# A change to a kernel

A Trainium2 kernel in raw Bass. Each change is traced through the code before it is run; then its result is given, and at the end why.

## The inputs

From the reference program:

~~~python
kernel_name = 'mk_early_fusion_d1_tok_img1024_r4_a6e3a4'
~~~

The reference program's inputs, by name, type and shape:

~~~text
x: float32 [32, 3, 96, 96]
txt: float32 [32, 77, 256]
L0_tok_W: float32 [256, 768]
L0_tok_b: float32 [256]
L0_tok_cls_token: float32 [1, 1, 256]
L0_tok_pos_enc: float32 [1, 37, 256]
L0_attn_Wq: float32 [256, 1024]
L0_attn_Wk: float32 [256, 1024]
L0_attn_Wv: float32 [256, 1024]
L0_attn_Wo: float32 [1024, 256]
L0_ffn_router_w: float32 [256, 8]
L0_ffn_router_b: float32 [8]
L0_ffn_w1: float32 [8, 256, 1024]
L0_ffn_b1: float32 [8, 1024]
L0_ffn_w2: float32 [8, 1024, 256]
L0_ffn_b2: float32 [8, 256]
~~~

## The kernel

This version passes the check below. Parts that the changes do not touch are left out, as marked.

~~~python
from contextlib import ExitStack
import concourse.bass as bass
from concourse import mybir
F32 = mybir.dt.float32
F32R = mybir.dt.float32r
BF16 = mybir.dt.bfloat16
I32 = mybir.dt.int32
ALU = mybir.AluOpType
ACT = mybir.ActivationFunctionType
AX = mybir.AxisListType
B, CH, IMG = 32, 3, 96
PX = 16
# ... lines 13 to 16 left out
D = 256
H, DK = 16, 64
HD = H * DK
E, HID = 8, 1024
# ... lines 21 to 26 left out
GB = 4
G = B // GB
GT = GB * T
KC = D // 128
HP = H // 2
PAIRS = HP * GB // 2
SH, JJ = 8, 2
JS = CH * JJ
# ... lines 35 to 37 left out
GATE0, ID = D, D + E
CT = CAP // T
MC = HID // 128
# ... lines 41 to 46 left out
LAST = G - 1
UNITS = G + 1
ROUTE_PARTS = [(2, 5, 5, 6, 5, 5)] * LAST + [(2, 4, 5, 6, 3, 4), (2, 4, 5, 6, 2, 4)]
CONSTS, SMALL = 9, 32
CLS = NP
assert CAP == CT * T and GT <= 512 and IMG == NPS * PX and SH * JJ == PX and SH * PX == 128
def build(nc, x, txt, tokW, tok_b, cls_token, pos_enc, Wq, Wk, Wv, Wo,
          router_w, router_b, w1, b1, w2, b2, out, slots):
    ctx = ExitStack()
    with ctx:
# ... lines 57 to 59 left out
        used = [base_addr]
        def place(name, shape, dt=F32):
# ... lines 62 to 64 left out
            t = nc.alloc_sbuf_tensor_at(name, shape, dt, offset=used[0])
            used[0] += -(-size // 32) * 32
            return t
        ident = place("ident", [128, 128])
        b1T = place("b1T", [128, E * MC])
        stage_a = place("stage_a", [128, 2048])
        x2T_at = used[0] - 4 * 2048
        stage_b = place("stage_b", [128, 2048])
        shared = used[0]
# ... lines 74 to 82 left out
        wo_hi = place("wo_hi", [128, HP, D], F32R)
        wo_lo = place("wo_lo", [128, HP, D], F32R)
        embW = place("embW", [128, JS, D])
        pix_at = used[0]
# ... lines 87 to 89 left out
        base = place("base", [NP + 1, D])
        hraw = place("hraw", [T, GB, D])
        xn = place("xn", [T, GB, D])
        h2 = place("h2", [T, GB, D])
        xT_hi = place("xT_hi", [128, KC, GT], F32R)
        xT_lo = place("xT_lo", [128, KC, GT], F32R)
        qk = place("qk", [128, 2, 2, GT])
        qT, kT = qk[:, 0], qk[:, 1]
        first_raw = [nc.alloc_sbuf_tensor_at(f"first_raw{g}", [FIRST, PX * IMG], F32, offset=o) for g, o in enumerate((used[0], pix_at))]
        first_pix = [nc.alloc_sbuf_tensor_at(f"first_pix{g}", [FIRST, 2, NPS, 128], F32, offset=o + 4 * PX * IMG) for g, o in enumerate((used[0], pix_at))]
        vv = place("vv", [T, GB, HD])
        tok_turned = nc.alloc_sbuf_tensor_at("tok_turned", [128, KC, JS, 128], F32, offset=used[0])
        first_W = nc.alloc_sbuf_tensor_at("first_W", [128, JS, D], F32, offset=used[0] + 4 * KC * JS * 128)
        sm = place("sm", [T, 2, 4, T])
        pr = place("pr", [T, 4, 4, T])
        pT = place("pT", [T, 2, 4, T])
        oT_at = used[0]
        oT_hi = place("oT_hi", [128, HP, GT], F32R)
        oT_lo = place("oT_lo", [128, HP, GT], F32R)
        oT_end = used[0]
        x2T = nc.alloc_sbuf_tensor_at("x2T", [128, KC, GT], F32, offset=x2T_at)
        hx = [place("hx0", [T, GB, D]), nc.alloc_sbuf_tensor_at("hx1", [T, GB, D], F32, offset=x2T_at + 4 * KC * GT)]
# ... lines 112 to 137 left out
        before = place("before", [T, GB + 1, E], BF16)
        po_ = place("po_", [T, TOPK, GB, E])
        ps_ = place("ps_", [T, TOPK, GB])
        sl0 = place("sl0", [T, TOPK, GB])
        over = place("over", [T, TOPK, GB])
        slot = place("slot", [T, TOPK, GB], I32)
        slot_last = place("slot_last", [T, TOPK, GB], I32)
        tokid = place("tokid", [T, GB])
        tokfix = place("tokfix", [T, GB])
        attention_end = used[0]
        used[0] = oT_at
        tok_raw = place("tok_raw", [128, KC, CH * PX * PX])
        b1_raw = place("b1_raw", [E * MC, 128])
        stage_c = place("stage_c", [128, 2048])
        stage_d = place("stage_d", [128, 2048])
        brow = place("brow", [NP + 1, D])
        fill = nc.alloc_sbuf_tensor_at("fill", [T, CT, ROW], F32, offset=x2T_at + 4 * 2048)
        assert used[0] <= oT_end and attention_end <= nc.sbuf_usable_end
        used[0] = shared
        w1_hi = place("w1_hi", [128, KC, HID], F32R)
        w1_lo = place("w1_lo", [128, KC, HID], F32R)
        w2_hi = [place(f"w2_hi{i}", [128, MC, D], F32R) for i in range(2)]
        w2_lo = [place(f"w2_lo{i}", [128, MC, D], F32R) for i in range(2)]
        b2b = place("b2b", [T, E, D])
        hid_hi = place("hid_hi", [128, MC, CAP], F32R)
        hid_lo = place("hid_lo", [128, MC, CAP], F32R)
# ... lines 164 to 169 left out
        ysum = place("ysum", [T, CT, D])
        yout = place("yout", [T, CT, D])
        assert used[0] <= nc.sbuf_usable_end, used[0]
# ... lines 173 to 181 left out
        tokW_in, b1_in, small_in = sem("tokW_in"), sem("b1_in"), sem("small_in")
        wv_in, wq_in, wk_in, wo_in = (sem(f"w{n}_in") for n in ("v", "q", "k", "o"))
        wv_hi, wq_hi, wk_hi, wo_hi_done = (sem(f"w{n}_hi") for n in ("v", "q", "k", "o"))
        wv_lo, wq_lo, wk_lo, wo_lo_done = (sem(f"w{n}_lo") for n in ("v", "q", "k", "o"))
        pix_in, text_in = sem("pix_in"), sem("text_in")
# ... lines 187 to 190 left out
        filled = sem("filled")
        act_drained, dve_drained = sem("act_drained"), sem("dve_drained")
# ... lines 193 to 203 left out
        w1_hi_done, w1_lo_done, w2_hi_done, w2_lo_done = (sem(n) for n in ("w1_hi_done", "w1_lo_done", "w2_hi_done", "w2_lo_done"))
        w1_in, w2_in = sem("w1_in"), sem("w2_in")
        e_filled, gelu_done, hid_hi_done, hid_done = (sem(n) for n in ("e_filled", "gelu_done", "hid_hi_done", "hid_done"))
        xs_hi, xs_done, y_done, gated, added = (sem(n) for n in ("xs_hi", "xs_done", "y_done", "gated", "added"))
# ... lines 208 to 215 stand in the diff
        ROUTE_LAST = [{14: (0,), 15: (1, 2)}, {12: (0,), 13: (1, 2), 14: (3, 4)}]
        AT_C = 2
        AT_DISPATCH = 4
        FIRST_HALF, SECOND_HALF = LAST, LAST + 1
# ... lines 220 to 222 left out
        def packed_units(g, i):
            return 2 * (g - 2) + i + 1
# ... lines 225 to 228 left out
        def unit_slice(v):
            return slice(unit_images(v)[0], unit_images(v)[-1] + 1)
# ... lines 231 to 236 left out
        def pair_at(m):
            f, n = divmod(m, PAIRS)
            return (f, n // 2, 2 * (n % 2)) if f < LAST else (f, n % HP, 2 * (n // HP))
        def qk_jobs(N):
            g, n = divmod(N, PAIRS)
            name, c = ("Q", HP * g + (n + 2) // 2) if n % 2 == 0 else ("K", HP * g + (n + 3) // 2)
            u = N + 3 - PAIRS * LAST
            if N >= 0 and c < HP * LAST:
                return [(name, c)]
            return [("QK", u)] if u in range(PAIRS) else []
        def last_cols(u):
            return u // 2 % 2, slice(u % 2 * 2 * T, (u % 2 + 1) * 2 * T)
        def value_jobs(g, n):
            if n == 0 and g > 0:
                return [(g, 3)]
            if g + 1 < G:
                return {14: [(g + 1, 0)], 15: [(g + 1, 1), (g + 1, 2)]}.get(n, [])
# ... lines 254 to 259 stand in the diff
                if n == AT_M and g + 2 < G:
                    jobs.append(("M", g + 2, "d"))
                if n == logits_at(g) == AT_X:
                    jobs.append(("L", g - 1, "d"))
                jobs += [(name, c, {"K": "a", "Q": "d", "QK": "ad"[c % 2]}[name]) for name, c in qk_jobs(PAIRS * g + n)]
                jobs += [("V", 2 * GB * f + 2 * b, "a") for f, b in value_jobs(g, n)]
                if n - AT_V2 in range(GB):
                    jobs.append(("V", 2 * GB * g + 2 * (n - AT_V2) + 1, "d"))
                if n == AT_E and g + 1 < G:
                    jobs += [("E", 2 * (g + 1) + i, "d") for i in range(2)]
                if n == AT_Y and g > 0:
                    jobs += [("Y", KC * (g - 1), "a"), ("Y", KC * (g - 1) + 1, "d")]
                if n == logits_at(g) == AT_L and g > 0:
                    jobs.append(("L", g - 1, "d"))
                if n - AT_O in range(2) and g > 0:
                    jobs.append(("O", 2 * (g - 1) + n - AT_O, "d"))
                if n == AT_C and g > 1:
                    jobs.append(("C", g - 2, "d"))
            if g == LAST and n - AT_HALF_O in range(2):
                jobs.append(("O", 2 * LAST + n - AT_HALF_O, "d"))
            if g == LAST and n == PAIRS - 1:
                jobs.append(("C", LAST - 1, "d"))
            return jobs
# ... lines 283 to 290 stand in the diff
        JOBS += [("Y", KC * FIRST_HALF, "a"), ("Y", KC * FIRST_HALF + 1, "d"), ("O", 2 * LAST + 2, "d"), ("L", FIRST_HALF, "d"), ("O", 2 * LAST + 3, "d"),
                 ("Y", KC * SECOND_HALF, "a"), ("Y", KC * SECOND_HALF + 1, "d"), ("C", FIRST_HALF, "d"), ("L", SECOND_HALF, "d"), ("C", SECOND_HALF, "d")]
        JOB_AT = {job[:2]: i for i, job in enumerate(JOBS)}
        def count(jobs, engine=None):
            return sum(1 for j in jobs if engine is None or engine in j[2])
        def job_bank(name, k):
            return bank[JOB_AT[name, k] % len(bank)]
        def job_filled(name, k):
            return JOB_AT[name, k] + 1
        def drained_by(name, k, engine):
            return count(JOBS[:JOB_AT[name, k] + 1], engine)
        def emptied(i):
            sems = {"a": act_drained, "d": dve_drained}
            return [(sems[e], count(JOBS[:i + 1], e)) for e in JOBS[i][2]]
# ... lines 305 to 309 left out
        NF, NX = 2 * MC, len(XJOBS)
# ... lines 311 to 327 left out
        STEPS = PAIRS * G
        def steps():
            for N in range(STEPS + LAG_O):
# ... lines 331 to 338 left out
        def patches(src, p, i, q, at):
            dst = tok[q, :, 2 * i:2 * i + 2].rearrange("p j b c n -> p j (b c n)")
            return dst, src[p, :].rearrange("p (t w) -> p w t", w=PX)[:, at:at + JJ]
# ... lines 342 to 347 stand in the diff
        def first_tokens(h):
            return tok[:, :, :, :, :].rearrange("p j b c n -> p (j b c n)")[:, h * CH * GB * NP:(h + 1) * CH * GB * NP]
        def turned_tokens(g, h, c):
            return (first_tokens(h)[:, c * GB * NP:(c + 1) * GB * NP].rearrange("p (b n m) -> p b n m", b=GB, m=NPS),
                    job_bank("P0", 2 * g + h)[:, 0:FIRST * NPS].rearrange("p (m b c n) -> p c b n m", m=NPS, b=GB, c=CH)[:, c])
        def attention_over(eng):
            eng.wait_ge(dispatched, 16 * TOPK * B)
            eng.wait_ge(out_set, 48 * G)
        @block.sync
        def _(sp):
            def rows_of_images(b):
                return x[b:b + 2].rearrange("b c (n r) w -> r (b c n) w", r=PX)
            def load_pixels(g, i):
                if (g, i) == (2, 0):
                    sp.wait_ge(filled, job_filled("P0", 3))
                else:
                    sp.wait_ge(packed, packed_units(g, i) - 1)
                src = rows_of_images(GB * g + 2 * i)
                for h in range(SH):
                    dst = pix[PX * h:PX * (h + 1), :].rearrange("r (n w) -> r n w", w=IMG)
                    sp.dma_start(dst[:, :, 0:IMG - JJ * h], src[:, :, JJ * h:IMG]).then_inc(pix_in, 16)
            def load_text(g):
                sp.dma_start(hraw[CLS + 1:T, :, :], txt[bass.ts(g, GB)].rearrange("b t d -> t b d")).then_inc(text_in, 16)
            def set_out(g):
                images = out[bass.ts(g, GT), :].rearrange("(b t) d -> t b d", t=T)
                sp.dma_start(images[1:1 + NP], h2[0:NP, :, :]).then_inc(out_set, 16)
                sp.dma_start(images[0:1], h2[CLS:CLS + 1, :, :]).then_inc(out_set, 16)
                sp.dma_start(images[1 + NP:T], h2[CLS + 1:T, :, :]).then_inc(out_set, 16)
            def load_first(g):
                sp.dma_start(first_raw[g][:, :], x[GB * g:GB * g + GB].rearrange("b c (n r) w -> (b c n) (r w)", r=PX)).then_inc(first_in[g], 16)
            load_first(0)
            sp.dma_start(tok_raw[:, :, :], tokW.rearrange("(c p) f -> p c f", p=128)).then_inc(tokW_in, 16)
            sp.wait_ge(tokW_in, 16)
            for h in range(2):
                images = slice(2 * h, 2 * h + 2)
                sp.dma_start(hraw[CLS + 1:T, images, :], txt[images].rearrange("b t d -> t b d")).then_inc(first_text[h], 16)
            sp.wait_ge(wv_in, 16)
            sp.dma_start(stage_c[:, :].rearrange("p (c n) -> p c n", c=KC), Wk.rearrange("(c p) n -> p c n", p=128)).then_inc(wk_in, 16)
            sp.dma_start(stage_b[:, :].rearrange("p (c n) -> p c n", c=KC), Wq.rearrange("(c p) n -> p c n", p=128)).then_inc(wq_in, 16)
            load_first(1)
            sp.dma_start(stage_d[:, :].rearrange("p (c n) -> p c n", c=HP), Wo.rearrange("(c p) n -> p c n", p=128)).then_inc(wo_in, 16)
            sp.dma_start(b1_raw[:, :], b1.rearrange("e (m p) -> (e m) p", p=128)).then_inc(b1_in, 16)
            sp.dma_start(router_sb[:, :, :], router_w.rearrange("(c p) e -> p c e", p=128)).then_inc(small_in, 16)
# ... lines 391 to 396 stand in the diff
                sp.dma_start(out[B * T:B * T + CAP, :].rearrange("(p t) r -> p t r", p=T), fill[:, :, 0:D]).then_inc(slots_cleared, 16)
            for g in range(G):
                if g + 1 < G:
                    sp.wait_ge(hx_done, 2 * g + 2)
                    load_text(g + 1)
                if g + 2 < G:
# ... lines 403 to 405 left out
                if g > 0:
                    wait_all(sp, drained("O", 2 * g - 1))
                    set_out(g - 1)
                if g + 3 < G:
                    load_pixels(g + 3, 0)
            wait_all(sp, drained("O", 2 * LAST + GB - 1))
            set_out(LAST)
            sp.wait_ge(wv_lo, 2)
            sp.wait_ge(wq_lo, 2)
            sp.wait_ge(slots_cleared, 16 * (E + 1))
            def load_w1(e):
                sp.dma_start(stage_a[:, :].rearrange("p (c n) -> p c n", c=KC), w1[bass.ds(e, 1)].rearrange("e (c p) n -> p (e c) n", p=128)).then_inc(w1_in, 16)
            def load_w2(e):
                sp.dma_start(stage_b[:, :].rearrange("p (c n) -> p c n", c=MC), w2[bass.ds(e, 1)].rearrange("e (c p) n -> p (e c) n", p=128)).then_inc(w2_in, 16)
            def load_slots(e):
                rows_of = slots[e * CAP:(e + 1) * CAP, :].rearrange("(p t) r -> p t r", p=T)
                for part, (t0, nt) in enumerate(SLOT_PARTS):
                    sp.dma_start(xs[e % 2][:, t0:t0 + nt, :], rows_of[:, t0:t0 + nt, :]).then_inc(slots_in[e % 2][part], 16)
            sp.wait_ge(filled, job_filled("L", SECOND_HALF))
            load_w1(0)
            load_w2(0)
            attention_over(sp)
            load_slots(0)
            load_slots(1)
            sp.dma_start(b2b[:, :, :], b2.rearrange("(o e) d -> o e d", o=1).broadcast_to([T, E, D])).then_inc(b2_in, 16)
            for e in range(1, E):
                sp.wait_ge(w1_lo_done, 4 * e)
                load_w1(e)
                sp.wait_ge(w2_lo_done, 4 * e)
                load_w2(e)
                if e + 1 < E:
                    sp.wait_ge(meta_done, 2 * e)
                    sp.wait_ge(xs_done, NX * e)
                    load_slots(e + 1)
            sp.wait_ge(added, 16 * CT * E)
        @block.gpsimd
        def _(pool):
            def after(*waits):
                wait_all(pool, waits)
            pool.memset(ident[:, :], 0.0).then_inc(ident_zero, 1)
            pool.memset(embT[:, :, :, NP:NP + 1], 0.0).then_inc(ident_zero, 1)
            pool.wait_ge(ident_zero, 2)
            pool.affine_select(out=ident[:, :], in_=ident[:, :], compare_op=ALU.not_equal, fill=1.0, base=0,
# ... lines 449 to 451 left out
            pool.dma_start(brow[0:NP, :], tok_b.rearrange("(o d) -> o d", o=1).broadcast_to([NP, D])).then_inc(base_in, 16)
# ... lines 453 to 457 left out
            def rstd(k, vareps, done, ve, out_t, images=slice(0, GB)):
# ... lines 459 to 501 left out
            pool.wait_ge(wq_lo, 2)
# ... lines 503 to 546 left out
        def _(act):
            act.wait_ge(ident_done, 1)
            act.activation(rs[0:1, 0, 0:1], ident[0:1, 0:1], ACT.Copy).then_inc(table_in, 1)
            def drain(name, k, dst, src):
                act.wait_ge(filled, job_filled(name, k))
                act.activation(dst, src, ACT.Copy).then_inc(act_drained, 1)
            def drain_x(g):
                for k in range(KC):
                    drain("X", KC * g + k, xT_hi[:, k, :], job_bank("X", KC * g + k)[:, 0:GT])
            def drain_k(c):
                drain("K", c, kT[:, c % 2, :], job_bank("K", c)[:, 0:GT])
            def drain_qk(u):
                i, cols = last_cols(u)
                drain("QK", u, qk[:, :, i, cols], job_bank("QK", u)[:, 0:GT].rearrange("p (w t) -> p w t", w=2))
            def drain_v(g, b):
                drain("V", 2 * GB * g + 2 * b, vv[:, b, 0:512], job_bank("V", 2 * GB * g + 2 * b)[0:T, :])
            def drain_y(v):
                tokens = slice(unit_images(v)[0] * T, (unit_images(v)[-1] + 1) * T)
                drain("Y", KC * v, x2T[:, 0, tokens], job_bank("Y", KC * v)[:, tokens])
            def drain_weights(name, k, dst):
                drain(name, k, dst[:, 2 * k:2 * k + 2, :], job_bank(name, k)[:, :].rearrange("p (j d) -> p j d", j=2))
            def pack_first(g, h):
                act.activation(*first_patches(g, h), ACT.Copy).then_inc(first_packed[h], 1)
            def drain_patches(g, h):
                act.wait_ge(filled, job_filled("P0", 2 * g + h))
# ... lines 572 to 574 left out
            def pack(g, i):
                act.wait_ge(pix_in, 16 * SH * packed_units(g, i))
                act.wait_ge(filled, job_filled("M", g - 1))
                dst, src = patches(pix, slice(0, 128), i, slice(0, 128), 0)
                act.activation(dst, src, ACT.Copy).then_inc(packed, 1)
            def split_high(dst, stage, arrived, done):
                act.wait_ge(arrived, 16)
                act.activation(dst, stage, ACT.Copy).then_inc(done, 1)
            def split_columns(at, half, stage, arrived, done):
                c = slice(half * 512, half * 512 + 512)
                split_high(wqkv_hi[:, :, at + half * 512:at + half * 512 + 512], stage[:, :].rearrange("p (c n) -> p c n", c=KC)[:, :, c], arrived, done)
            def drain_first_x(h):
                for k in range(KC):
                    drain("X0", KC * h + k, xT_hi[:, k, 2 * h * T:(2 * h + 2) * T], job_bank("X0", KC * h + k)[:, 0:2 * T])
# ... lines 589 to 592 left out
            drain_weights("W0", 1, first_W)
            drain_patches(0, 0)
            split_columns(2 * HD, 0, stage_a, wv_in, wv_hi)
# ... lines 596 to 599 left out
            for k in range(JS // 2):
                drain_weights("W", k, embW)
            split_columns(HD, 0, stage_c, wk_in, wk_hi)
            drain_first_x(0)
            split_columns(0, 0, stage_b, wq_in, wq_hi)
            drain_v(0, 0)
            drain_first_x(1)
            for b in range(1, GB):
                drain_v(0, b)
                if b == 1:
                    split_columns(HD, 1, stage_c, wk_in, wk_hi)
                if b == 2:
                    split_columns(2 * HD, 1, stage_a, wv_in, wv_hi)
            act.wait_ge(first_in[1], 16)
# ... lines 614 to 623 stand in the diff
            def take_outputs(m):
# ... lines 625 to 633 stand in the diff
            for N, g, n in steps():
                if g < G:
                    if n == AT_X and g + 1 < G:
                        drain_x(g + 1)
                    for name, c in qk_jobs(N - 1):
                        if name == "K":
                            drain_k(c)
# ... lines 641 to 649 left out
                if LAG_T <= N < STEPS + LAG_T:
# ... lines 651 to 653 left out
                if N < STEPS:
# ... lines 655 to 658 left out
                        a = act.activation(pr[:, N % 4, i, :], sm[:, N % 2, i, :], ACT.Exp, bias=nb[:, N % 2, i:i + 1],
                                           scale=SCALE, accum_out=rs[:, N % 4, i:i + 1])
                    a.then_inc(exp_done, 1)
                if 0 < g < G and n == logits_at(g) + 1:
# ... lines 663 to 670 stand in the diff
            router_exp(SECOND_HALF)
            def split_w1(e, k):
                if k == 0:
                    act.wait_ge(w1_in, 16 * (e + 1))
                c = slice(k % 2 * 512, k % 2 * 512 + 512)
                act.activation(w1_hi[:, k // 2, c], stage_a[:, :].rearrange("p (c n) -> p c n", c=KC)[:, k // 2, c], ACT.Copy).then_inc(w1_hi_done, 1)
            def split_w2(e, k):
                if k == 0:
                    act.wait_ge(w2_in, 16 * (e + 1))
                c = slice(2 * k, 2 * k + 2)
                act.activation(w2_hi[e % 2][:, c, :], stage_b[:, :].rearrange("p (c n) -> p c n", c=MC)[:, c, :], ACT.Copy).then_inc(w2_hi_done, 1)
# ... lines 682 to 685 left out
            def first_layer(e):
                for j in range(NF):
                    i, m = divmod(j, MC)
# ... lines 689 to 693 left out
                    act.activation(gl[:, j % 4, 0:SPLIT_N[i]], ebank("H", e, j)[:, 0:SPLIT_N[i]], ACT.Gelu,
                                   bias=b1T[:, MC * e + m:MC * e + m + 1]).then_inc(gelu_done, 1)
# ... lines 696 to 720 left out
        def _(dve):
            def split_low(lo, whole, hi, done):
                dve.tensor_tensor(lo, whole, hi.bitcast(F32), ALU.subtract).then_inc(done, 1)
            def drain(name, k, dst, src):
                dve.wait_ge(filled, job_filled(name, k))
                dve.tensor_copy(dst, src).then_inc(dve_drained, 1)
            def drain_x(g):
                for k in range(KC):
                    dve.wait_ge(filled, job_filled("X", KC * g + k))
                    dve.wait_ge(act_drained, drained_by("X", KC * g + k, "a"))
                    split_low(xT_lo[:, k, :], job_bank("X", KC * g + k)[:, 0:GT], xT_hi[:, k, :], dve_drained)
            def drain_q(c):
                drain("Q", c, qT[:, c % 2, :], job_bank("Q", c)[:, 0:GT])
            def drain_qk(u):
                i, cols = last_cols(u)
                drain("QK", u, qk[:, :, i, cols], job_bank("QK", u)[:, 0:GT].rearrange("p (w t) -> p w t", w=2))
            def drain_v(g, b):
                k = 2 * GB * g + 2 * b + 1
                drain("V", k, vv[:, b, 512:1024], job_bank("V", k)[0:T, :])
            def drain_o(g, i):
                dve.wait_ge(filled, job_filled("O", 2 * g + i))
# ... lines 742 to 745 left out
            def drain_last_o(b):
                dve.wait_ge(filled, job_filled("O", 2 * LAST + b))
                dve.wait_ge(out_set, 48 * LAST)
                dve.tensor_tensor(h2[:, b, :], job_bank("O", 2 * LAST + b)[0:T, 0:D], hx[LAST % 2][:, b, :], ALU.add).then_inc(dve_drained, 1)
            def drain_y(v):
                tokens = slice(unit_images(v)[0] * T, (unit_images(v)[-1] + 1) * T)
                drain("Y", KC * v + 1, x2T[:, 1, tokens], job_bank("Y", KC * v + 1)[:, tokens])
# ... lines 753 to 761 left out
            def drain_embedded(g):
                for k in range(KC):
                    src = job_bank("M", g)[:, k * GB * NP:(k + 1) * GB * NP].rearrange("p (b n) -> p b n", b=GB)
                    if k == 0:
                        dve.wait_ge(filled, job_filled("M", g))
                    m = dve.tensor_copy(embT[:, k, :, 0:NP], src)
                m.then_inc(dve_drained, 1)
            def drain_first_x(h):
                for k in range(KC):
                    dve.wait_ge(filled, job_filled("X0", KC * h + k))
                    dve.wait_ge(act_drained, drained_by("X0", KC * h + k, "a"))
                    tokens = slice(2 * h * T, (2 * h + 2) * T)
                    split_low(xT_lo[:, k, tokens], job_bank("X0", KC * h + k)[:, 0:2 * T], xT_hi[:, k, tokens], dve_drained)
            def split_columns(at, half, stage, hi_done, lo_done):
                c, d = slice(half * 512, half * 512 + 512), slice(at + half * 512, at + half * 512 + 512)
                dve.wait_ge(hi_done, half + 1)
                split_low(wqkv_lo[:, :, d], stage[:, :].rearrange("p (c n) -> p c n", c=KC)[:, :, c], wqkv_hi[:, :, d], lo_done)
            def drain_e(g, i):
                dve.wait_ge(filled, job_filled("E", 2 * g + i))
                dve.tensor_tensor(hraw[0:NP + 1, 2 * i:2 * i + 2, :], job_bank("E", 2 * g + i)[0:NP + 1, :].rearrange("p (k d) -> p k d", k=2),
                                  base[:, None, :].broadcast_to([NP + 1, 2, D]), ALU.add).then_inc(dve_drained, 1)
            def vareps(k, mv, ve, moments_of, done, images=slice(0, GB)):
                dve.wait_ge(moments_of, k + 1)
                dve.tensor_scalar(ve[:, images], mv[:, images, 1], EPS, None, ALU.add).then_inc(done, 1)
            def drain_weights(name, k, dst):
                drain(name, k, dst[:, 2 * k:2 * k + 2, :], job_bank(name, k)[:, :].rearrange("p (j d) -> p j d", j=2))
            def drain_patches(g, h):
                dve.wait_ge(filled, job_filled("P0", 2 * g + h))
# ... lines 790 to 792 left out
            def first_statistics(h):
# ... lines 794 to 799 left out
                vareps(h, mv1, ve1, moments1, vareps1, slice(2 * h, 2 * h + 2))
# ... lines 801 to 806 left out
            for k in (0, 2):
                drain_weights("W0", k, first_W)
            drain_patches(0, 1)
            split_columns(2 * HD, 0, stage_a, wv_hi, wv_lo)
# ... lines 811 to 814 left out
            drain_embedded(0)
# ... lines 816 to 820 left out
            first_normalise(1)
            split_columns(HD, 0, stage_c, wk_hi, wk_lo)
            drain_first_x(1)
            split_columns(0, 0, stage_b, wq_hi, wq_lo)
# ... lines 825 to 833 stand in the diff
            def route(v, part):
                k, im, images = unit_group(v), unit_slice(v), unit_images(v)
                many = len(images)
                at = [routed_after(v, part) - ROUTE_PARTS[v][part]]
# ... lines 838 to 843 left out
                if part == 0:
                    dve.wait_ge(filled, job_filled("L", v))
                    dve.tensor_tensor(lg[:, im, :], job_bank("L", v)[0:T, 0:many * E].rearrange("p (b e) -> p b e", e=E),
# ... lines 847 to 886 left out
                if part == 5:
                    slots_of = slot if v < LAST else slot_last
                    dve.wait_ge(filled, job_filled("C", v))
# ... lines 890 to 893 left out
                    dve.tensor_tensor(po_[:, :, im, :], oh[:, :, im, :], job_bank("C", v)[0:T, 0:many * E].rearrange("p (o b e) -> p o b e", o=1, e=E).broadcast_to([T, TOPK, many, E]),
# ... lines 895 to 905 left out
            def normalise_rows(v, b):
# ... lines 907 to 910 left out
                normalise(b, rows[k % 2][:, b, 0:D], h2[:, b, :], mv2, rstd2, xn2_done)
# ... lines 912 to 918 left out
            def give_low_outputs(m):
                _, c, b = pair_at(m)
                dve.wait_ge(o_hi, m + 1)
                split_low(oT_lo[:, c, b * T:(b + 2) * T], o_bank[m % 2][:, 0:2 * T], oT_hi[:, c, b * T:(b + 2) * T], o_lo)
            def mask_scores(N):
# ... lines 924 to 926 left out
                    m = dve.tensor_tensor_reduce(sm[:, N % 2, i, :], score_bank[i % 2][0:T, o:o + T], mask[:, :],
                                                 1.0, NEG, ALU.add, ALU.max, mx[:, N % 2, i:i + 1])
                m.then_inc(max_done, 1)
# ... lines 930 to 935 stand in the diff
                    for name, c in qk_jobs(N - 1):
                        if name == "Q":
                            drain_q(c)
# ... lines 939 to 942 left out
                    if n == AT_E + 1 and g + 1 < G:
# ... lines 944 to 953 left out
                    if n == AT_X and g + 1 < G:
# ... lines 955 to 959 left out
                if N == STEPS:
                    last_moments(FIRST_HALF)
                    route(LAST - 1, 5)
                if N < STEPS and N % 2 == 0:
                    mask_scores(N)
                if 1 <= N <= STEPS:
# ... lines 966 to 969 left out
                if N < STEPS and N % 2 == 0:
                    mask_scores(N + 1)
                if 0 < g < G:
# ... lines 973 to 980 left out
                        normalise_rows(g - 1, b)
                    if n != logits_at(g) + 1:
                        for part in (ROUTE_NOW if g + 1 < LAST else ROUTE_LAST[g + 1 - LAST]).get(n, ()):
# ... lines 984 to 992 stand in the diff
                if g + 1 < G:
                    if n == min(STATS1):
                        dve.wait_ge(text_in, 16 * (g + 1))
# ... lines 996 to 1021 left out
            def w1_low(e):
                for k in range(4):
                    c = slice(k % 2 * 512, k % 2 * 512 + 512)
                    dve.wait_ge(w1_hi_done, 4 * e + k + 1)
                    split_low(w1_lo[:, k // 2, c], stage_a[:, :].rearrange("p (c n) -> p c n", c=KC)[:, k // 2, c], w1_hi[:, k // 2, c], w1_lo_done)
            def w2_low(e, k):
                c = slice(2 * k, 2 * k + 2)
                dve.wait_ge(w2_hi_done, 4 * e + k + 1)
                split_low(w2_lo[e % 2][:, c, :], stage_b[:, :].rearrange("p (c n) -> p c n", c=MC)[:, c, :], w2_hi[e % 2][:, c, :], w2_lo_done)
            def drain_slots(e):
                for i, (k, (t0, nt)) in enumerate(XJOBS):
                    dve.wait_ge(xs_hi, NX * e + i + 1)
                    split_low(xsT_lo[:, k, t0 * T:(t0 + nt) * T], ebank("S", e, i)[:, 0:nt * T],
                              xsT_hi[:, k, t0 * T:(t0 + nt) * T], xs_done)
            def first_layer(e):
                for j in range(NF):
                    i, m = divmod(j, MC)
# ... lines 1039 to 1049 left out
                    split_low(hid_lo[:, m, s:s + w], gl[:, j % 4, 0:w], hid_hi[:, m, s:s + w], hid_done)
                    if e == 0 and j in (2, 4, 6, 8):
                        w2_low(0, j // 2 - 1)
            def second_layer(e, t):
# ... lines 1054 to 1058 left out
                dve.tensor_tensor(ysum[:, t, :], ebank("Y", e, t)[0:T, 0:D], b2b[:, e, :], ALU.add).then_inc(y_done, 1)
# ... lines 1060 to 1075 left out
        def _(pe):
            def claim(name, k):
                wait_all(pe, bank_free(name, k))
                return job_bank(name, k)
            def embed(g):
                pe.wait_ge(packed, packed_units(g, 1))
                wait_all(pe, drained("W", JS // 2 - 1))
# ... lines 1083 to 1087 left out
                m.then_inc(filled, 1)
            def transpose_first(g):
                for h in range(2):
                    dst = claim("P0", 2 * g + h)
                    pe.wait_ge(first_packed[h], g + 1)
                    for m_ in range(NPS):
                        m = pe.transpose(dst[:, m_ * FIRST:(m_ + 1) * FIRST], first_pix[g][:, h, m_, :], ident[0:FIRST, 0:FIRST])
                    m.then_inc(filled, 1)
            def embed_first(g):
                for k in range(JS // 2):
                    wait_all(pe, drained("W0", k))
                for h in range(2):
                    wait_all(pe, drained("P0", 2 * g + h))
                dst = claim("M", g)
                for k in range(KC):
                    for h in range(2):
                        for c in range(CH):
                            m = pe.matmul(dst[:, k * GB * NP:(k + 1) * GB * NP], first_W[:, 2 * c + h, k * 128:(k + 1) * 128],
                                          first_tokens(h)[:, c * GB * NP:(c + 1) * GB * NP], start=(h + c == 0), stop=(h + c == CH))
                m.then_inc(filled, 1)
            def transpose_patches(g):
                wait_all(pe, drained("M", g))
                for i in range(2):
                    dst = claim("E", 2 * g + i)
                    for b in (2 * i, 2 * i + 1):
                        for k in range(KC):
                            o = b % 2 * D + k * 128
                            m = pe.transpose(dst[0:NP + 1, o:o + 128], embT[:, k, b, :], ident[:, :])
                    m.then_inc(filled, 1)
            def transpose_first_tokens(h):
                for k in range(KC):
                    dst = claim("X0", KC * h + k)
                    for i in range(2):
                        pe.wait_ge(xn_done, 2 * h + i + 1)
                        m = pe.transpose(dst[:, i * T:(i + 1) * T], xn[:, 2 * h + i, k * 128:(k + 1) * 128], ident[0:T, 0:T])
                    m.then_inc(filled, 1)
            def transpose_tokens(name, v, src, ready):
                for k in range(KC):
                    dst = claim(name, KC * v + k)
                    for b in unit_images(v) if name == "Y" else range(GB):
                        pe.wait_ge(ready, GB * unit_group(v) + b + 1)
                        m = pe.transpose(dst[:, b * T:(b + 1) * T], src[:, b, k * 128:(k + 1) * 128], ident[0:T, 0:T])
                    m.then_inc(filled, 1)
            def tokens_split(g):
                wait_all(pe, drained("X", KC * g + KC - 1) if g else drained("X0", 2 * KC - 1))
            def project(name, c):
                if c % HP == 0:
                    tokens_split(c // HP)
                if c < HP:
                    pe.wait_ge({"K": wk_lo, "Q": wq_lo}[name], 1 + c // (HP // 2))
                dst = claim(name, c)[:, 0:GT]
                col = (0 if name == "Q" else HD) + c % HP * 128
# ... lines 1140 to 1142 left out
                m.then_inc(filled, 1)
            def project_last(u):
                if u == 0:
                    tokens_split(LAST)
                dst = claim("QK", u)
                tokens = slice(u // HP * 2 * T, (u // HP + 1) * 2 * T)
                for w in range(2):
                    col = w * HD + u % HP * 128
# ... lines 1151 to 1153 left out
                m.then_inc(filled, 1)
            def project_v(g, b, half):
# ... lines 1156 to 1158 left out
                dst = claim("V", 2 * GB * g + 2 * b + half)[0:T, :]
                col = 2 * HD + half * 512
                for k in range(KC):
                    m = halves(dst, (xT_hi[:, k, b * T:(b + 1) * T], xT_lo[:, k, b * T:(b + 1) * T]),
                               (wqkv_hi[:, k, col:col + 512], wqkv_lo[:, k, col:col + 512]), k == 0, k == KC - 1, pe)
                m.then_inc(filled, 1)
# ... lines 1165 to 1171 stand in the diff
                        m = halves(dst[0:T, (b % 2) * D:(b % 2 + 1) * D],
                                   (oT_hi[:, c, b * T:(b + 1) * T], oT_lo[:, c, b * T:(b + 1) * T]),
                                   (wo_hi[:, c, :], wo_lo[:, c, :]), c == 0, c == HP - 1, pe)
                m.then_inc(filled, 1)
            def project_last_o(b):
                dst = claim("O", 2 * LAST + b)
                pe.wait_ge(o_lo, PAIRS * LAST + HP * (b // 2 + 1))
                for c in range(HP):
                    m = halves(dst[0:T, 0:D], (oT_hi[:, c, b * T:(b + 1) * T], oT_lo[:, c, b * T:(b + 1) * T]),
                               (wo_hi[:, c, :], wo_lo[:, c, :]), c == 0, c == HP - 1, pe)
                m.then_inc(filled, 1)
            def logits(v):
                wait_all(pe, drained("Y", KC * v) + drained("Y", KC * v + 1))
                dst = claim("L", v)
# ... lines 1186 to 1188 left out
                m.then_inc(filled, 1)
            def stay_warm(n):
                for i in range(n):
                    pe.matmul(score_bank[1][:, 0:128], ident[:, :], ident[:, :], start=True, stop=True)
            def count_places(v):
                pe.wait_ge(routed, routed_after(v, 4))
                im = unit_slice(v)
                dst = claim("C", v)[0:T, 0:len(unit_images(v)) * E]
                pe.matmul(dst, upto[:, :], chosen[:, im, :], start=True, stop=False)
                pe.matmul(dst, ones[:, :], before[:, im, :], start=False, stop=True).then_inc(filled, 1)
            def scores(N):
                i, o = N // 2 % 2, N % 2 * 2 * T
                f, c, b0 = pair_at(N)
                if N % 2 == 0:
                    for job in (("K", HP * f + c), ("Q", HP * f + c)) if f < LAST else (("QK", N % PAIRS), ("QK", N % PAIRS + 1)):
                        wait_all(pe, drained(*job))
                    if N > 0:
                        pe.wait_ge(max_done, N)
                for b in range(2):
                    tokens = slice(o + b * T, o + (b + 1) * T)
                    for h in range(2):
                        head = slice(h * DK, (h + 1) * DK)
                        m = pe.matmul(score_bank[h][0:T, tokens], qT[head, i, tokens], kT[head, i, tokens], start=True, stop=True)
                        if b == 1:
                            m.then_inc(scores_done, 1)
            def transpose_probs(m):
# ... lines 1215 to 1217 left out
                for i in range(4):
                    p = pe.transpose(pT_bank[0:T, i * T:(i + 1) * T], pr[:, m % 4, i, :], ident[0:T, 0:T])
# ... lines 1220 to 1232 left out
            def transpose_weights(name, k, src):
                dst = claim(name, k)
                for i, j in enumerate((2 * k, 2 * k + 1)):
                    for dc in range(KC):
                        o = i * D + dc * 128
                        m = pe.transpose(dst[:, o:o + 128], src(dc, j), ident[:, :])
                m.then_inc(filled, 1)
            pe.wait_ge(tokW_in, 16)
            for k in range(JS // 2):
# ... lines 1242 to 1247 left out
            for k in range(JS // 2):
                transpose_weights("W", k, lambda dc, j: tok_turned[:, dc, j, :])
            stay_warm(6)
            transpose_first_tokens(0)
            project_v(0, 0, 0)
            transpose_first_tokens(1)
            for b in range(1, GB):
# ... lines 1255 to 1280 stand in the diff
                    if n == logits_at(g) == AT_X:
                        logits(g - 1)
                    for name, c in qk_jobs(N):
                        if name == "QK":
# ... lines 1285 to 1291 left out
                    if n == AT_E and g + 1 < G:
# ... lines 1293 to 1318 left out
            def transpose_slots(e):
                for i, (k, (t0, nt)) in enumerate(XJOBS):
# ... lines 1321 to 1323 left out
                    for t in range(nt):
                        m = pe.transpose(dst[:, t * T:(t + 1) * T], xs[e % 2][:, t0 + t, k * 128:(k + 1) * 128], ident[0:T, 0:T])
                    m.then_inc(e_filled, 1)
            def first_layer(e):
                pe.wait_ge(w1_lo_done, 4 * (e + 1))
                for j in range(NF):
                    if j in (0, MC):
                        pe.wait_ge(xs_done, NX * e + (KC if j == 0 else NX))
                    i, m_ = divmod(j, MC)
# ... lines 1333 to 1338 left out
            def second_layer(e, t):
                if t in (0, FIRST_TILES):
                    pe.wait_ge(hid_done, NF * e + (MC if t == 0 else NF))
                dst = e_claim("Y", e, t)
                for m_ in range(MC):
                    m = halves(dst[0:T, 0:D], (hid_hi[:, m_, t * T:(t + 1) * T], hid_lo[:, m_, t * T:(t + 1) * T]),
                               (w2_hi[e % 2][:, m_, :], w2_lo[e % 2][:, m_, :]), m_ == 0, m_ == MC - 1, pe)
# ... lines 1346 to 1359 left out
def kernel(**inputs):
# ... lines 1361 to 1365 left out
    for name in _INS:
        a = np.ascontiguousarray(inputs[name])
        arrays[f"in_{name}_dram"] = a
        args.append(nc.dram_tensor(f"in_{name}_dram", a.shape, mybir.dt.from_np(a.dtype), kind="ExternalInput").ap())
# ... lines 1370 to 1374 left out
~~~

## The check

Each version is built for the chip and then run in the instruction-level simulator with its race detector on. The run must end, and the outputs must be finite and agree with the reference within bounds. A version can fail by a data race, a semaphore race, a deadlock, NaN or inf, wrong values, a read of memory that it has not written, or a refusal by the build. The simulator fills memory that was never written with NaN and refuses most reads of bytes that still belong to an earlier tile. The race detector takes semaphore waits and drains, with what follows from them, as order. Queue order serves between TensorE's matmuls and transposes, except in the row-tile case below; on another engine it does not order a compute instruction's write after an earlier compute instruction's read, whatever the distance. It also counts as data races, when nothing orders them, two engines on one PSUM bank and 32-partition quadrant, reads included; two matmuls from different row tiles of one tiling mode into one bank and quadrant; and two Pool instructions in which different Q7 cores both read or both write the same 16 partitions, the cores being counted from each operand's start partition. A wait on an engine's compute instruction covers its earlier compute instructions. Most reads of SBUF or PSUM bytes last written under another tensor's name are refused, padding included.

## Change 1, to the kernel above

~~~diff
--- before.py
+++ after.py
@@ -208,8 +208,9 @@
         block = ctx.enter_context(nc.Block())
         LAG_T, LAG_O = 3, 5
         AT_O, AT_V2, AT_E, AT_Y, AT_L, AT_X, AT_M = 4, 5, 6, 10, 11, 13, 13
-        AT_PACK, AT_RSTD1, AT_RSTD2 = [(2, 11)] + [(5, 11)] * (G - 1), 10, 8
+        AT_PACK, AT_RSTD1, AT_RSTD2 = [(4, 11)] + [(5, 11)] * (G - 1), 10, 8
         AT_WO = 2
+        AT_B = 2
         STATS2, MOMENTS2, NORM2 = {6: (0, 1), 7: (2, 3)}, 7, {9: (0, 1, 2, 3)}
         STATS1, MOMENTS1, NORM1 = {8: (0, 1), 9: (2, 3)}, 9, {11: (0, 1), 12: (2, 3)}
         ROUTE_NOW, ROUTE_NEXT = {12: (0,), 14: (1,), 15: (2,)}, {0: 3, 1: 4, 3: 5}
@@ -254,6 +255,8 @@
             return []
         def step_jobs(g, n):
             jobs = []
+            if (g, n) == (0, AT_B):
+                jobs.append(("B", 0, "d"))
             if g < G:
                 if n == AT_X and g + 1 < G:
                     jobs += [("X", KC * (g + 1) + k, "ad") for k in range(KC)]
@@ -283,8 +286,7 @@
         JOBS = ([("W0", 0, "d"), ("W0", 1, "a"), ("W0", 2, "d"), ("P0", 0, "a"), ("P0", 1, "d"), ("M", 0, "d"), ("E", 0, "d"), ("E", 1, "d")]
                 + [("W", k, "a") for k in range(JS // 2)] + [("X0", 0, "ad"), ("X0", 1, "ad"),
                  ("V", 0, "a"), ("X0", 2, "ad"), ("X0", 3, "ad")]
-                + [("V", 2 * b, "a") for b in range(1, GB)] + [("K", 0, "a"), ("Q", 0, "d"), ("K", 1, "a"), ("P0", 2, "a"), ("P0", 3, "a"), ("M", 1, "d"), ("B", 0, "d")])
-        PROLOGUE = len(JOBS)
+                + [("V", 2 * b, "a") for b in range(1, GB)] + [("K", 0, "a"), ("Q", 0, "d"), ("P0", 2, "a"), ("P0", 3, "a"), ("K", 1, "a"), ("M", 1, "d")])
         for g_ in range(G + 1):
             for n_ in range(PAIRS if g_ < G else LAG_O):
                 JOBS += step_jobs(g_, n_)
@@ -342,6 +344,9 @@
         def turned_weights(dc):
             return (tok_turned[:, dc].rearrange("p (c j) (h r) -> p c j h r", j=JJ, h=SH),
                     tok_raw[:, dc, :].rearrange("p (c r h j) -> p c j h r", c=CH, h=SH, j=JJ))
+        def wo_half(dst, i):
+            c = slice(i * HP // 2, (i + 1) * HP // 2)
+            return dst[:, c, :], stage_d[:, :].rearrange("p (c n) -> p c n", c=HP)[:, c, :]
         def first_patches(g, h):
             return (first_pix[g][:, h].rearrange("p m (r w) -> p m r w", w=PX),
                     first_raw[g][:, h * (PX // 2) * IMG:(h + 1) * (PX // 2) * IMG].rearrange("p (r m w) -> p m r w", r=PX // 2, w=PX))
@@ -391,6 +396,7 @@
             sp.dma_start(router_bb[:, :, :], router_b.rearrange("(o b e) -> o b e", o=1, b=1).broadcast_to([T, GB, E])).then_inc(small_in, 16)
             load_pixels(2, 0)
             def clear_slots():
+                sp.wait_ge(pix_in, 16 * SH * packed_units(2, 1))
                 sp.wait_ge(fill_done, 2)
                 for e in range(E):
                     sp.dma_start(slots[e * CAP:(e + 1) * CAP, :].rearrange("(p t) r -> p t r", p=T), fill[:, :, :]).then_inc(slots_cleared, 16)
@@ -614,10 +620,9 @@
             pack_first(1, 0)
             drain_k(0)
             pack_first(1, 1)
-            drain_k(1)
             drain_patches(1, 0)
             drain_patches(1, 1)
-            split_columns(0, 1, stage_b, wq_in, wq_hi)
+            drain_k(1)
             def router_exp(v):
                 act.wait_ge(routed, routed_after(v, 0))
                 act.activation(ex[:, unit_slice(v), :], ls[:, unit_slice(v), :], ACT.Exp).then_inc(lexp_done, 1)
@@ -625,9 +630,9 @@
                 f, c, b = pair_at(m)
                 act.wait_ge(o_done, m + 1)
                 if m == 0:
-                    act.wait_ge(filled, PROLOGUE)
+                    act.wait_ge(filled, job_filled("B", 0))
                     act.wait_ge(wk_lo, 2)
-                    act.wait_ge(wo_lo_done, 1)
+                    act.wait_ge(wo_lo_done, 2)
                 elif f > 0 and c == 0:
                     act.wait_ge(filled, job_filled("O", 2 * (f - 1) + b // 2))
                 act.activation(oT_hi[:, c, b * T:(b + 2) * T], o_bank[m % 2][:, 0:2 * T], ACT.Copy).then_inc(o_hi, 1)
@@ -663,8 +668,10 @@
                     router_exp(g - 1)
                 if g + 2 < G and n in AT_PACK[g]:
                     pack(g + 2, AT_PACK[g].index(n))
-                if N == AT_WO:
-                    split_high(wo_hi[:, :, :], stage_d[:, :].rearrange("p (c n) -> p c n", c=HP), wo_in, wo_hi_done)
+                if N - AT_WO in range(2):
+                    split_high(*wo_half(wo_hi, N - AT_WO), wo_in, wo_hi_done)
+                if N == 0:
+                    split_columns(0, 1, stage_b, wq_in, wq_hi)
             drain_y(FIRST_HALF)
             router_exp(FIRST_HALF)
             drain_y(SECOND_HALF)
@@ -825,9 +832,6 @@
             split_columns(HD, 1, stage_c, wk_hi, wk_lo)
             drain_q(0)
             split_columns(2 * HD, 1, stage_a, wv_hi, wv_lo)
-            drain_embedded(1)
-            split_columns(0, 1, stage_b, wq_hi, wq_lo)
-            drain("B", 0, b1T[:, :], job_bank("B", 0)[:, 0:E * MC])
             dve.wait_ge(consts_done, CONSTS)
             def over_experts(ap):
                 return ap[:, :, None].broadcast_to([T, ap.shape[1], E])
@@ -930,6 +934,11 @@
                 dve.wait_ge(max_done, N + 1)
                 dve.tensor_scalar(nb[:, N % 2, :], mx[:, N % 2, :], -SCALE, None, ALU.mult).then_inc(bias_done, 1)
             for N, g, n in steps():
+                if N == 1:
+                    drain_embedded(1)
+                    split_columns(0, 1, stage_b, wq_hi, wq_lo)
+                if N == AT_B + 1:
+                    drain("B", 0, b1T[:, :], job_bank("B", 0)[:, 0:E * MC])
                 if g < G:
                     if n == AT_M + 1 and g + 2 < G:
                         drain_embedded(g + 2)
@@ -984,9 +993,10 @@
                             route(g - 1, part)
                 if 1 < g < G and n in ROUTE_NEXT and n != AT_C + 1:
                     route(g - 2, ROUTE_NEXT[n])
-                if N == AT_WO + 1:
-                    dve.wait_ge(wo_hi_done, 1)
-                    split_low(wo_lo[:, :, :], stage_d[:, :].rearrange("p (c n) -> p c n", c=HP), wo_hi[:, :, :], wo_lo_done)
+                if N - AT_WO - 1 in range(2):
+                    dve.wait_ge(wo_hi_done, N - AT_WO)
+                    whole = wo_half(wo_lo, N - AT_WO - 1)
+                    split_low(*whole, wo_half(wo_hi, N - AT_WO - 1)[0], wo_lo_done)
                 if N == STEPS + 2:
                     for b in unit_images(FIRST_HALF):
                         normalise_rows(FIRST_HALF, b)
@@ -1165,7 +1175,7 @@
             def project_o(g, i):
                 dst = claim("O", 2 * g + i)
                 if g == 0:
-                    pe.wait_ge(wo_lo_done, 1)
+                    pe.wait_ge(wo_lo_done, 2)
                 pe.wait_ge(o_lo, PAIRS * g + PAIRS - 1 + i)
                 for b in (2 * i, 2 * i + 1):
                     for c in range(HP):
@@ -1255,26 +1265,29 @@
                 project_v(0, b, 0)
             project("K", 0)
             project("Q", 0)
+            transpose_first(1)
+            for N in range(2):
+                scores(N)
             project("K", 1)
-            transpose_first(1)
             embed_first(1)
-            pe.wait_ge(b1_in, 16)
-            dst = claim("B", 0)
-            pe.transpose(dst[:, 0:E * MC], b1_raw[:, :], ident[0:E * MC, 0:E * MC]).then_inc(filled, 1)
             pe.wait_ge(consts_done, CONSTS)
-            pe.wait_ge(small_in, SMALL)
             for N, g, n in steps():
                 if n == AT_X and g + 1 < G:
                     transpose_tokens("X", g + 1, xn, xn_done)
                 if n % 2 == 0:
                     for m in (N, N + 1):
-                        if m < STEPS:
+                        if 1 < m < STEPS:
                             scores(m)
                     for m in (N - LAG_O, N - LAG_O + 1):
                         if 0 <= m < STEPS:
                             weigh_values(m)
                 if LAG_T <= N < STEPS + LAG_T:
                     transpose_probs(N - LAG_T)
+                if N == AT_B:
+                    pe.wait_ge(b1_in, 16)
+                    dst = claim("B", 0)
+                    pe.transpose(dst[:, 0:E * MC], b1_raw[:, :], ident[0:E * MC, 0:E * MC]).then_inc(filled, 1)
+                    pe.wait_ge(small_in, SMALL)
                 if g < G:
                     if n == AT_M and g + 2 < G:
                         embed(g + 2)
~~~

### Trace

1. Hunks in order.
 - AT_PACK[0] goes from (2, 11) to (4, 11), and AT_B = 2 is new.
 - `step_jobs` gains ("B", 0, "d") at (0, 2).
 - The prologue JOBS tail becomes K0, Q0, P0-2, P0-3, K1, M1; PROLOGUE goes.
 - `wo_half` is new: slices of wo_hi, wo_lo and stage_d.
 - `clear_slots` gains a wait on pix_in.
 - ACT: drain_k(1) goes after the patch drains; Wq's second high half moves to the end of N=0; Wo's high part goes in halves at N=2 and 3; `take_outputs(0)` waits on B and on wo_lo_done 2.
 - DVE: M1, Wq's low half and B move to N=1, 1 and 3; Wo's low part goes in halves at N=3 and 4.
 - PE: scores(0) and (1) move before K1, B moves to N=2, and wo_lo_done becomes 2.

2. Does JOBS still match the order in which PE increments `filled`? PE runs K0, Q0, transpose_first(1) (P0-2, P0-3), scores (which claim no bank), K1, embed_first(1) (M1). JOBS has the same. Step 0: qk_jobs(0) gives Q, c=(0+2)//2=1. Step 1: K, c=(1+3)//2=2. Step 2: JOBS puts B before Q2, and PE's `if N == AT_B` stands before the `if g < G` jobs. Step 3 gives K3. The orders agree.

3. Drain counters. The "a" jobs are K0, P0-2, P0-3, K1, K2; ACT runs drain_k(0), drain_patches(1,0), (1,1), drain_k(1), then K2 at N=2. The "d" jobs are Q0, M1, Q1, B, Q2; DVE runs drain_q(0), then at N=1 drain_embedded(1) followed by drain_q(1), then at N=3 B followed by drain_q(2). In both places the new block is at the head of the loop, before `qk_jobs(N - 1)`. Each count names the right drain.

4. Bank reuse. The length of `bank` is in left-out lines, so take a tight case of three. K1 reuses Q0's bank (DVE prologue), M1 reuses P0-2's, Q1 reuses P0-3's, K2 reuses K1's: all drained before the loops. B at N=2 reuses M1's bank, drained at DVE N=1. Q2 reuses Q1's, also DVE N=1. K3 reuses K2's, ACT N=2. Q3 at N=4 reuses B's, DVE N=3. None needs a drain that itself waits for the claiming job.

5. The early scores. scores(0) waits for K0 and Q0; scores(1) has no further wait. Both write `score_bank[h]`, columns 0:2T and 2T:4T. In the loop `1 < m < STEPS` skips 0 and 1 at N=0, and N=2 issues 2 and 3 after max_done 2. So each is issued once. They read only qT and kT slot 0. Could drain_k(2) overwrite kT slot 0 under them? It waits for K2's `filled`, issued later on PE, and a wait on an engine's compute instruction covers its earlier compute instructions. drain_k(1) writes slot 1. The consts_done wait now follows scores 0 and 1, which read no constant.

6. Wq's second half. ACT at the end of N=0 increments wq_hi to 2; its exp(0) needs bias_done 1 from DVE's N=0 mask_scores(0), which needs only the early scores. DVE at N=1 waits for M1: embed_first(1) needs ACT's patch drains, made before the loop. Then it waits wq_hi 2 and increments wq_lo to 2. The first reader of columns 512 and up is Q4, at N=6, under wq_lo 1+4//4=2. There is no cycle here.

7. stage_b's next owner. x2T_at is stage_a's start, so `fill` at x2T_at+8192 begins at stage_b. Could Pool clear it under the later reads? `pool.wait_ge(wq_lo, 2)` stands on Pool, and wq_lo 2 follows DVE's wq_hi 2, hence both reads. This depends on the fill following that wait, in left-out lines.

8. That Pool wait is now satisfied only at DVE N=1, while DVE has `wait_ge(consts_done, CONSTS)` before its loop. Does Pool make all nine constants before the wq_lo wait? If any came after it, Pool and DVE would wait on each other. Both stretches around the wait are left out, so no printed line shows such a cycle or excludes it. This stays a risk.

9. Wo in halves, HP=8: i=0 gives 0:4, i=1 gives 4:8, all columns once. ACT increments wo_hi_done at N=2 and 3; DVE waits 1 at N=3 and 2 at N=4, and `split_low(lo, whole, hi)` receives lo half, stage_d half, hi half in that order. Operands are SBUF float32 and float32r with 128 partitions, shaped as before. PE's project_o(0, .) waits 2 and reads all eight.

10. take_outputs(0) now needs wo_lo_done 2, from DVE N=4. Its call is left out, yet `range(STEPS + LAG_O)` ends at STEPS+4, which fits output m at N=m+5, so m=0 at N=5. If DVE's give_low_outputs(0) likewise stands at N=5, nothing before the N=4 split waits on o_hi. PE's weigh_values at N=4 comes after scores(4) and (5), which DVE's masks need.

11. Overwriting the staging with oT. b1_raw is read by B: ACT waits `job_filled("B", 0)`. stage_c: wk_lo 2. stage_d: wo_lo_done 2, behind both DVE reads and, through wo_hi_done 2, both ACT reads. With half-counts the old threshold 1 would be short; both printed waits, ACT's and PE's, say 2. DVE's oT_lo writes wait for o_hi, hence for all of this.

12. clear_slots waits 16*8*2=256 on pix_in. Eight DMAs of load_pixels(2, 0) give 128; the other 128 come from load_pixels(2, 1), gated by packed ≥ 1, which ACT gives at N=4. Is clear_slots called after that load? The three hidden lines under `if g + 2 < G` fit the load followed by a guarded call; the order is not printed. The next increments, load_pixels(3, 0), wait packed 2, so 256 can be met by exactly those sixteen DMAs. No ambiguous count.

13. pack(2, 0) at N=4 waits filled M1, so tok's readers are done. pack(2, 1) at N=11 needs pix_in 256, and embed(2) at N=13 needs packed 2. load_pixels(2, 0) still waits P0-3's new `filled` index, which covers reads of first_pix[1] and, through first_packed, first_raw[1].

14. Moved waits: b1_in precedes B; small_in at N=2 precedes the first logits, which come only for g > 0. DVE's b1T write precedes the expert phase. embT from M1 is read at N=6 behind `drained("M", 1)`. The printed use of PROLOGUE is replaced.

15. Weighing: every printed order, count and slice agrees. The riskiest new access is the write of oT over stage_d and b1_raw, closed by `act.wait_ge(wo_lo_done, 2)` and the wait on B. What remains are two possible deadlocks in left-out lines, the Pool constants first and the clear_slots call second; nothing printed shows either. The forecast is a pass.

Verdict before the run: it passes the check (chance of passing: 79 in 100).

### Result

The version failed with a data race.

~~~text
RaceCondition: Single-core race (core 0)
WRITE(pr_83) without proper synchronization with prior op READ(first_W_81) which is PE instruction #133, but this WRITE is only synchronized with PE instructions through #132.
Prior Instruction I-7646 :  PE Matmult wait:S[act_drained]>=15 out=[dt.float32@bank0_set:[[512, 128], [1, 144]]] in=[dt.float32@tok_66_set:[[864, 128], [1, 144]], dt.float32@first_W_81_set:[[1536, 128], [1, 128]]] start_tensor_calc=True stop_tensor_calc=False tile_size=(128, 128) tile_position=(0, 0) 
Current Instruction I-1713 : ACT Activation out=[dt.float32@pr_83_set+570:[[1824, 114], [1, 114]], dt.float32@rs_94_set+5:[[16, 114], [1, 1]]] in=[dt.float32@sm_82_set+570:[[912, 114], [1, 114]], dt.float32@nb_93_set+5:[[8, 114], [1, 1]], 0.125, 0] func=ActivationFunctionType.Exp 
~~~

## Trying a fix

The prior instruction is PE's first matmul of embed_first(1), #133, reading first_W; the current one is ACT's Exp writing pr at element 570, so N=1, i=1 (456 + 114, with T=114). From the address where sm starts, tok_turned takes bytes 0 to 6144, first_W 6144 to 12288, sm 0 to 3648 and pr 3648 to 10944. That Exp writes 5928 to 6384, of which 6144 to 6384 are inside first_W; slot 0 of pr ends at 5472. Change 1 put scores(0) and scores(1) before embed_first(1), so exp(1) no longer has job M1 behind it: scores and K1 cover PE only through #132. ACT must wait for M1's `filled` before exp(1). The end of ACT's N=0 keeps the early scores and leaves exp(0) free. sm stays inside tok_turned, whose last PE reads precede all scores.

~~~diff
--- before.py
+++ after.py
@@ -673,4 +673,5 @@
                 if N == 0:
                     split_columns(0, 1, stage_b, wq_in, wq_hi)
+                    act.wait_ge(filled, job_filled("M", 1))
             drain_y(FIRST_HALF)
             router_exp(FIRST_HALF)
~~~

M1's increment sits on the last matmul that reads first_W, so every later ACT write to pr follows all of those reads; pT is written after later PE transposes. PE needs only prologue drains to reach M1, and ACT has made its own before the loop, so the wait adds no cycle. The remaining risks are a fault that this race hid: the unprinted place of the Pool constants and the unprinted call of clear_slots. A pass is likely. Chance of passing: 82 in 100.

The patched version passed the check.

The run confirms that M1's fill, awaited at the end of ACT's N=0, orders the Exp writes from step 1 on behind `embed_first(1)`. Neither the Pool constants nor the `clear_slots` call deadlocked. The patched version was not run on a chip. The patch cures the race and keeps both early scores; it gives up only the overlap of exp(1), and ACT work after it, with the matmuls of `embed_first(1)`. No other printed place needs the same wait.

## Why change 1 failed

The deciding rule is the check's: a write must be ordered after another engine's earlier read of the same bytes, by semaphore waits or drains and what follows from them, and a wait on an engine's compute instruction covers that instruction and its earlier compute instructions, not that engine's later ones. Before the change both scores followed `embed_first(1)` on PE, so the chain of scores, max, bias and exp protected the overlap unasked.

The Trainium skill's architecture page also calls unsynchronised concurrent access to the same memory a real hazard, so a chip could read overwritten weights. Whether its timing would collide was not run.

The trace in hindsight. No step visited `sm` and `pr` against `first_W`. Step 5 asked what the early scores read and whether `kT` was safe, but not which later writes they release. Step 6 stated the decisive fact, that exp(0) "needs bias_done 1 from DVE's N=0 mask_scores(0), which needs only the early scores", and used it only to exclude a cycle. A second `if N < STEPS and N % 2 == 0` in the same loop step runs `mask_scores(N + 1)`, so nothing printed holds exp(1) back for the embedding.

Printed code was enough to raise the question, though `T` stands in left-out lines and the exact extents come from the message. `first_W` lies at `used[0] + 4 * KC * JS * 128`, and the next lines place `sm` and `pr` from the same `used[0]`. `embed_first` reads `first_W`, and the diff moves it behind the scores. Step 11 checked overlays for `oT` and staging only, and step 13 only `tok`, `first_pix` and `first_raw`. Step 15's claim that "every printed order, count and slice agrees" was therefore false, as were its choice of riskiest access and its claim that only two possible deadlocks remained.

To carry over. When a producer is moved ahead of other work on its queue, list every write its semaphore chain releases, and compare those bytes with buffers the overtaken work still reads, including tensors placed by explicit offset over the same region.
